# A change to a kernel

A Trainium2 kernel in Tile for eight cores. Each change is traced through the code before it is run; then its result is given, and at the end why.

## The inputs

From the reference program:

~~~python
kernel_name = 'mk_decoder_preln_d1_seqx_r4_de38f0'
~~~

The reference program's inputs, by name, type and shape, before any split over the cores:

~~~text
x: bfloat16 [2, 1024, 256]
ctx_768: bfloat16 [2, 64, 192]
L0_attn_Wq: bfloat16 [256, 256]
L0_attn_Wk: bfloat16 [256, 256]
L0_attn_Wv: bfloat16 [256, 256]
L0_attn_Wo: bfloat16 [256, 256]
L0_attn_W_down_kv: bfloat16 [256, 64]
L0_attn_W_up_k: bfloat16 [64, 256]
L0_attn_W_up_v: bfloat16 [64, 256]
L0_xattn_q_w: bfloat16 [256, 256]
L0_xattn_q_b: bfloat16 [256]
L0_xattn_kv_w: bfloat16 [192, 512]
L0_xattn_kv_b: bfloat16 [512]
L0_xattn_proj_w: bfloat16 [256, 256]
L0_xattn_proj_b: bfloat16 [256]
L0_ffn_Wr: bfloat16 [256, 16]
L0_ffn_Wg: bfloat16 [16, 256, 128]
L0_ffn_Wu: bfloat16 [16, 256, 128]
L0_ffn_Wd: bfloat16 [16, 128, 256]
L0_ffn_Sg: bfloat16 [256, 256]
L0_ffn_Su: bfloat16 [256, 256]
L0_ffn_Sd: bfloat16 [256, 256]
~~~

## The kernel

This version passes the check below.

~~~python
import ml_dtypes
import numpy as np
import concourse.bass as bass
from concourse import mybir
from concourse.libnrt import PhysicalAddress, get_dma_mask_from_physical, logical_to_physical_core_id
ACT = mybir.ActivationFunctionType
ALU = mybir.AluOpType
AX = mybir.AxisListType
F32 = mybir.dt.float32
BF = mybir.dt.bfloat16
F16 = mybir.dt.float16
U32 = mybir.dt.uint32
RATE = 0.01 * 0.01
SHIFT = 30.0
EPS = 1e-5
def input_shard_spec():
    return {"x": ("core_a", None, None), "ctx_768": ("core_a", None, None)}
def _tables():
    j = np.arange(1024, dtype=np.float64)
    f = np.zeros((4, 2, 1152), np.float64)
    for r in range(4):
        up = (j + 256 * r < 1024).astype(np.float64)
        up[:256] = 1.0
        f[r, 0, :1024] = up * np.exp(-RATE * j)
        f[r, 1, :1024] = (1 - up) * np.exp(RATE * (j - 1024))
        f[r, 1, 1024:] = np.exp(RATE * j[:128])
    f = np.broadcast_to(f[:, None, :, None, :], (4, 4, 2, 16, 1152)).reshape(4, 128, 1152)
    i = np.arange(256, dtype=np.float64)
    sg = np.exp(RATE * np.stack([i, -i])) / 16.0
    g = np.zeros((4, 2, 16, 2, 4, 128))
    for h in range(4):
        for pm in range(2):
            g[h, pm, :, :, h, :] = sg[pm].reshape(2, 128)
    k = np.arange(128)
    m = np.minimum(1.0, np.exp(2 * RATE * (k[:, None] - k[None, :])))
    maskk = np.zeros((8, 16, 8, 64))
    for h in range(8):
        maskk[h, :, h, :] = 1
    maskv = np.zeros((2, 64, 2, 17))
    for h in range(2):
        maskv[h, :, h, :] = 1
    sel = np.zeros((128, 8, 2, 64))
    for h in range(16):
        sel[h, h // 2, h % 2, :] = -1
    f32 = lambda a, *s: np.ascontiguousarray(a.reshape(*s), dtype=np.float32)
    return (
        f32(f, 512, 1152),
        f32(g, 128, 1024),
        f32(m, 128, 128),
        f32(maskk, 128, 512),
        f32(maskv, 128, 34),
        np.ascontiguousarray(sel.reshape(128, 1024)).astype(ml_dtypes.bfloat16),
        np.eye(128, dtype=np.float16),
        np.eye(128).astype(ml_dtypes.bfloat16),
        np.broadcast_to(np.arange(16, dtype=np.float32), (128, 16)).copy(),
    )
def kernel(tc, ins, outs):
    nc = tc.nc
    out = outs[0]
    V, S, G, T, SP = nc.vector, nc.scalar, nc.gpsimd, nc.tensor, nc.sync
    ftab, gtab, mtab, mkt, mvt, selt, idt, idbt, iot = [
        nc.inline_tensor(a, name=f"tab{n}") for n, a in enumerate(_tables())
    ]
    from contextlib import ExitStack
    with ExitStack() as es:
        cp = es.enter_context(tc.tile_pool(name="const", bufs=1))
        wp = es.enter_context(tc.tile_pool(name="work", bufs=2))
        pp_ = es.enter_context(tc.tile_pool(name="probs", bufs=4))
        ps_s = es.enter_context(tc.tile_pool(name="ps_s", bufs=2, space=bass.MemoryType.PSUM))
        ps_o = es.enter_context(tc.tile_pool(name="ps_o", bufs=1, space=bass.MemoryType.PSUM))
        ps_m = es.enter_context(tc.tile_pool(name="ps_m", bufs=2, space=bass.MemoryType.PSUM))
        def ctile(shape, dt, name):
            return cp.tile(shape, dt, name=name, tag=name)
        def mps(shape, dt=F32):
            return ps_m.tile(shape, dt, name="mps", tag="mps")
        x = ins["x"]
        pid = SP.partition_id()
        r4 = SP.snap(pid % 4)
        xr = [ctile([128, 2, 256], BF, f"xr{p}") for p in range(4)]
        fac = ctile([128, 1152], F32, "fac")
        def load_x(p):
            SP.dma_start(
                out=xr[p][:],
                in_=x[0, bass.ds(((r4 + p) % 4) * 256, 256), :].rearrange("(t p) d -> p t d", p=128),
            )
        def load(eng, shape, src, name, dt=BF):
            t = ctile(shape, dt, name)
            eng.dma_start(out=t[:], in_=src)
            return t
        load_x(0)
        wk = load(S, [128, 2, 256], ins["L0_attn_Wk"].rearrange("(p j) n -> p j n", j=2), "wk")
        wv = load(S, [128, 2, 256], ins["L0_attn_Wv"].rearrange("(p j) n -> p j n", j=2), "wv")
        wq = load(SP, [128, 2, 256], ins["L0_attn_Wq"].rearrange("(p j) n -> p j n", j=2), "wq")
        ident = load(S, [128, 128], idt[:, :], "ident", F16)
        wd_ = load(S, [128, 2, 64], ins["L0_attn_W_down_kv"].rearrange("(m p) c -> p m c", p=128), "wdn")
        gt = ctile([128, 2, 4, 128], F32, "gt")
        gv = gtab.rearrange("p (t h q) -> p t h q", t=2, h=4)
        SP.dma_start(out=gt[:, 0], in_=gv[:, 0])
        wup = ctile([128, 2, 256], BF, "wup")
        G.memset(wup[:], 0.0)
        SP.dma_start(out=wup[0:64, 0, :], in_=ins["L0_attn_W_up_k"][:, :])
        SP.dma_start(out=wup[0:64, 1, :], in_=ins["L0_attn_W_up_v"][:, :])
        SP.dma_start(out=fac[:], in_=ftab[bass.ds(r4 * 128, 128), :])
        for p in range(1, 4):
            load_x(p)
        mt = load(SP, [128, 128], mtab[:, :], "mt", F32)
        SP.dma_start(out=gt[:, 1], in_=gv[:, 1])
        identb = load(SP, [128, 128], idbt[:, :], "identb", BF)
        ctx = load(SP, [64, 192], ins["ctx_768"][0], "ctx")
        kvw = ctile([128, 2, 512], BF, "kvw")
        G.memset(kvw[:], 0.0)
        SP.dma_start(out=kvw[:, 0, :], in_=ins["L0_xattn_kv_w"][0:128, :])
        SP.dma_start(out=kvw[0:64, 1, :], in_=ins["L0_xattn_kv_w"][128:192, :])
        brow = ctile([128, 4, 256], BF, "brow")
        G.memset(brow[:], 0.0)
        SP.dma_start(out=brow[0:1, 0, :], in_=ins["L0_xattn_q_b"][:].unsqueeze(0))
        SP.dma_start(out=brow[0:1, 1:3, :], in_=ins["L0_xattn_kv_b"][:].unsqueeze(0).rearrange("o (a n) -> o a n", a=2))
        SP.dma_start(out=brow[0:1, 3, :], in_=ins["L0_xattn_proj_b"][:].unsqueeze(0))
        wo = load(SP, [128, 2, 256], ins["L0_attn_Wo"].rearrange("(c p) n -> p c n", p=128), "wo")
        qw = load(SP, [128, 2, 256], ins["L0_xattn_q_w"].rearrange("(p j) n -> p j n", j=2), "qw")
        pw = load(SP, [128, 2, 256], ins["L0_xattn_proj_w"].rearrange("(c p) n -> p c n", p=128), "pw")
        mk = load(SP, [128, 512], mkt[:, :], "mk", F32)
        mv_ = load(SP, [128, 34], mvt[:, :], "mv", F32)
        sel = load(SP, [128, 8, 128], selt.rearrange("p (a b) -> p a b", a=8), "sel", BF)
        iota = load(SP, [128, 16], iot[:, :], "iota", F32)
        wr = load(SP, [128, 2, 16], ins["L0_ffn_Wr"].rearrange("(p j) e -> p j e", j=2), "wr")
        sgw = load(SP, [128, 2, 256], ins["L0_ffn_Sg"].rearrange("(p j) n -> p j n", j=2), "sgw")
        suw = load(SP, [128, 2, 256], ins["L0_ffn_Su"].rearrange("(p j) n -> p j n", j=2), "suw")
        sdw = load(SP, [128, 2, 256], ins["L0_ffn_Sd"].rearrange("(c p) n -> p c n", p=128), "sdw")
        wg, wu, wd = [], [], []
        for q in range(4):
            es4 = slice(4 * q, 4 * q + 4)
            wg.append(load(SP, [128, 4, 2, 128], ins["L0_ffn_Wg"][es4].rearrange("e (p j) n -> p e j n", j=2), f"wg{q}"))
            wu.append(load(SP, [128, 4, 2, 128], ins["L0_ffn_Wu"][es4].rearrange("e (p j) n -> p e j n", j=2), f"wu{q}"))
            wd.append(load(SP, [128, 4, 256], ins["L0_ffn_Wd"][es4].rearrange("e f n -> f e n"), f"wd{q}"))
        mhalf = ctile([128, 2], F32, "mhalf")
        V.memset(mhalf[:], -0.5)
        zer = ctile([128, 272], F16, "zer")
        G.memset(zer[:], 0.0)
        ones = ctile([128, 128], F16, "ones")
        G.memset(ones[:], 1.0)
        nshift = ctile([128, 1], F32, "nshift")
        V.memset(nshift[:], -SHIFT)
        vaug = ctile([128, 8, 16, 17], F16, "vaug")
        G.memset(vaug[:], 1.0)
        wkd = ctile([128, 2, 128], F16, "wkd")
        G.memset(wkd[:], 0.0)
        mpad = [ctile([128, 128], BF, f"mpad{t}") for t in range(2)]
        for t in range(2):
            G.memset(mpad[t][:], 0.0)
        wqd = ctile([128, 2, 16, 2, 16], BF, "wqd")
        wupd = ctile([128, 16, 2, 16], BF, "wupd")
        for j in range(2):
            G.tensor_copy(out=wqd[:, j], in_=wq[:, j].rearrange("p (h d) -> p h d", d=16).unsqueeze(2).to_broadcast([128, 16, 2, 16]))
        G.tensor_copy(out=wupd[:], in_=wup[:, 0].rearrange("p (h d) -> p h d", d=16).unsqueeze(2).to_broadcast([128, 16, 2, 16]))
        wkv = ctile([128, 2, 256], F16, "wkv")
        V.tensor_add(out=wkv[:], in0=wk[:], in1=wv[:])
        wkvT = ctile([128, 2, 2, 128], F16, "wkvT")
        tp = mps([128, 2, 2, 128], F16)
        for m in range(2):
            for j in range(2):
                T.transpose(tp[:, m, j, :], wkv[:, j, m * 128 : (m + 1) * 128], ident[:])
        S.copy(out=wkvT[:], in_=tp[:])
        wps = mps([128, 2, 64])
        for j in range(2):
            for m in range(2):
                T.matmul(wps[:, j, :], wkvT[:, m, j, :], wd_[:, m, :], start=(m == 0), stop=(m == 1))
        S.copy(out=wkd[:, :, 0:64], in_=wps[:])
        def layernorm_T(src, n, eng, tag):
            st = wp.tile([128, n, 6], F32, name="st", tag="st" + tag)
            mv = wp.tile([128, n, 2], F32, name="mvv", tag="mvv" + tag)
            for i in range(n):
                V.bn_stats(out=st[:, i, :], in_=src[i])
            for i in range(n):
                V.bn_aggr(out=mv[:, i, :], in_=st[:, i, :])
            ve = wp.tile([128, n], F32, name="ve", tag="ve" + tag)
            V.tensor_scalar(out=ve[:], in0=mv[:, :, 1], scalar1=EPS, scalar2=None, op0=ALU.add)
            rs = wp.tile([128, n], F32, name="rs", tag="rs" + tag)
            G.tensor_tensor(out=rs[:], in0=ve[:], in1=mhalf[:, 0:n], op=ALU.pow)
            xh = wp.tile([128, n, 256], F16, name="xh", tag="xh" + tag)
            for i in range(n):
                V.tensor_scalar(out=xh[:, i, :], in0=src[i], scalar1=mv[:, i, 0:1], scalar2=rs[:, i : i + 1], op0=ALU.subtract, op1=ALU.mult)
            tp = mps([128, 2, n * 128], F16)
            for i in range(n):
                for j in range(2):
                    T.transpose(tp[:, j, i * 128 : (i + 1) * 128], xh[:, i, :].rearrange("p (d j) -> p j d", j=2)[:, j, :], ident[:])
            return tp
        xT = [ctile([128, 2, 256], F16, f"xT{p}") for p in range(4)]
        lat = [ctile([128, 256], F16, f"lat{p}") for p in range(4)]
        k2 = [ctile([128, 4, 256], F16, f"k2_{p}") for p in range(4)]
        k2b = ctile([128, 4, 128], F16, "k2b")
        qbd = [[ctile([128, 4, 128], F16, f"qbd{t}_{g}") for g in range(4)] for t in range(2)]
        def make_q(t):
            for g in range(4):
                qp = mps([128, 128])
                for j in range(2):
                    T.matmul(qp[:], wqd[:, j, 4 * g : 4 * g + 4].rearrange("p h a d -> p (h a d)"), xT[0][:, j, t * 128 : (t + 1) * 128], start=(j == 0), stop=(j == 1))
                V.tensor_tensor(out=qbd[t][g][:], in0=qp[:].unsqueeze(1).to_broadcast([128, 4, 128]), in1=gt[:, t], op=ALU.mult)
        def make_kv(p):
            tp = layernorm_T([xr[p][:, 0, :], xr[p][:, 1, :]], 2, V, "a")
            V.tensor_copy(out=xT[p][:], in_=tp[:])
            if p == 0:
                make_q(0)
            lp = mps([128, 256])
            for j in range(2):
                T.matmul(lp[:], wkd[:, j, :], xT[p][:, j, :], start=(j == 0), stop=(j == 1))
            V.tensor_copy(out=lat[p][:], in_=lp[:])
            for gh in range(2):
                kp = mps([128, 2, 256])
                for gi in range(2):
                    g = 2 * gh + gi
                    T.matmul(kp[:, gi, :], wupd[:, 4 * g : 4 * g + 4].rearrange("p h a d -> p (h a d)"), lat[p][:])
                V.tensor_tensor(out=k2[p][:, 2 * gh : 2 * gh + 2, :], in0=kp[:], in1=fac[:, p * 256 : (p + 1) * 256].unsqueeze(1).to_broadcast([128, 2, 256]), op=ALU.mult)
                if p == 0:
                    V.tensor_tensor(out=k2b[:, 2 * gh : 2 * gh + 2, :], in0=kp[:, :, 0:128], in1=fac[:, 1024:1152].unsqueeze(1).to_broadcast([128, 2, 128]), op=ALU.mult)
            vp = mps([128, 2, 256])
            for t in range(2):
                T.matmul(vp[:, t, :], lat[p][:, t * 128 : (t + 1) * 128], wup[:, 1, :])
            V.tensor_copy(out=vaug[:, 2 * p : 2 * p + 2, :, 0:16], in_=vp[:].rearrange("p t (h d) -> p t h d", d=16))
        o_ps = {}
        def open_o(t):
            o = ps_o.tile([128, 16, 17], F32, name=f"o{t}", tag=f"o{t}")
            T.matmul(o[:].rearrange("p h d -> p (h d)"), zer[:, 0:128], zer[:], start=True, stop=False, skip_group_check=True)
            o_ps[t] = o
        def attn(t, kt, last):
            for half in range(2):
                s = ps_s.tile([128, 2, 512], F32, name="s", tag="s")
                for gi in range(2):
                    g = 2 * half + gi
                    lhs = k2b[:, g, :] if (t == 1 and kt == 0) else k2[kt // 2][:, g, (kt % 2) * 128 : (kt % 2) * 128 + 128]
                    T.matmul(s[:, gi, :], lhs, qbd[t][g][:].rearrange("p h q -> p (h q)"))
                src = s[:].rearrange("p a n -> p (a n)")
                if kt == t:
                    sd = wp.tile([128, 1024], F32, name="sd", tag="sd")
                    V.tensor_tensor(out=sd[:].rearrange("p (h q) -> p h q", q=128), in0=s[:].rearrange("p a (h q) -> p (a h) q", q=128), in1=mt[:].unsqueeze(1).to_broadcast([128, 8, 128]), op=ALU.mult)
                    src = sd[:]
                pr = pp_.tile([128, 8, 128], BF, name="pr", tag="pr")
                S.activation(out=pr[:].rearrange("p h q -> p (h q)"), in_=src, func=ACT.Exp, bias=nshift[:])
                for hh in range(8):
                    h = half * 8 + hh
                    T.matmul(o_ps[t][:, h, :], pr[:, hh, :], vaug[:, kt, h, :], start=False, stop=last, skip_group_check=True)
        def normalise(o, t, name):
            rl = wp.tile([128, 16], F32, name="rl", tag="rl")
            V.reciprocal(out=rl[:], in_=o[:, :, 16])
            on = wp.tile([128, 256], F16, name="on", tag="on")
            V.tensor_tensor(out=on[:].rearrange("p (h d) -> p h d", d=16), in0=o[:, :, 0:16], in1=rl[:].unsqueeze(2).to_broadcast([128, 16, 16]), op=ALU.mult)
            tp = mps([128, 2, 128], F16)
            for c in range(2):
                T.transpose(tp[:, c, :], on[:, c * 128 : (c + 1) * 128], ident[:])
            oT = wp.tile([128, 2, 128], F16, name="oT", tag="oT")
            V.tensor_copy(out=oT[:], in_=tp[:])
            return oT
        kbd = ctile([128, 2, 512], F16, "kbd")
        vbd = ctile([128, 8, 34], F16, "vbd")
        def cross_prep():
            ctp = mps([128, 2, 64], BF)
            T.transpose(ctp[:, 0, :], ctx[:, 0:128], identb[0:64, 0:64])
            T.transpose(ctp[0:64, 1, :], ctx[:, 128:192], identb[0:64, 0:64])
            cT = ctile([128, 2, 2, 64], BF, "cT")
            G.memset(cT[:], 0.0)
            for a in range(2):
                V.tensor_copy(out=cT[:, 0, a, :], in_=ctp[:, 0, :])
                V.tensor_copy(out=cT[0:64, 1, a, :], in_=ctp[0:64, 1, :])
            for gg in range(2):
                kp = mps([128, 64])
                for c in range(2):
                    T.matmul(kp[:], kvw[:, c, gg * 128 : (gg + 1) * 128], cT[:, c, 0, :], start=(c == 0), stop=False)
                T.matmul(kp[:], brow[:, 1, gg * 128 : (gg + 1) * 128], ones[:, 0:64], start=False, stop=True)
                V.tensor_tensor(out=kbd[:, gg].rearrange("p (h k) -> p h k", k=64), in0=kp[:].unsqueeze(1).to_broadcast([128, 8, 64]), in1=mk[:].rearrange("p (h k) -> p h k", k=64), op=ALU.mult)
            vp = mps([128, 256])
            for c in range(2):
                T.matmul(vp[:], cT[:, c].rearrange("p a k -> p (a k)"), kvw[:, c, 256:512], start=(c == 0), stop=False)
            T.matmul(vp[:], ones[:], brow[:, 2, :], start=False, stop=True)
            v5 = vbd[:].rearrange("p a (b d) -> p a b d", d=17)
            for pr in range(8):
                V.tensor_tensor(out=v5[:, pr, :, 0:16], in0=vp[:, pr * 32 : (pr + 1) * 32].rearrange("p (b d) -> p b d", d=16), in1=mv_[:].rearrange("p (b d) -> p b d", d=17)[:, :, 0:16], op=ALU.mult)
                V.tensor_copy(out=v5[:, pr, :, 16:17], in_=mv_[:].rearrange("p (b d) -> p b d", d=17)[:, :, 16:17])
        x2 = [ctile([128, 256], F32, f"x2_{t}") for t in range(2)]
        xT3 = [ctile([128, 2, 128], F16, f"xT3_{t}") for t in range(2)]
        cw = [ctile([128, 16], F16, f"cw{t}") for t in range(2)]
        def chain(t):
            oT = normalise(o_ps[t], t, "a")
            ap = mps([128, 256])
            for c in range(2):
                T.matmul(ap[:], oT[:, c, :], wo[:, c, :], start=(c == 0), stop=(c == 1))
            x1 = wp.tile([128, 256], F32, name="x1", tag="x1")
            V.tensor_tensor(out=x1[:], in0=ap[:], in1=xr[0][:, t, :], op=ALU.add)
            tp = layernorm_T([x1[:]], 1, V, "b")
            x2T = wp.tile([128, 2, 128], F16, name="x2T", tag="x2T")
            V.tensor_copy(out=x2T[:], in_=tp[:])
            qp = mps([128, 2, 128])
            for gg in range(2):
                for j in range(2):
                    T.matmul(qp[:, gg, :], qw[:, j, gg * 128 : (gg + 1) * 128], x2T[:, j, :], start=(j == 0), stop=False)
                T.matmul(qp[:, gg, :], brow[:, 0, gg * 128 : (gg + 1) * 128], ones[:], start=False, stop=True)
            q2 = wp.tile([128, 2, 128], F16, name="q2", tag="q2")
            V.tensor_scalar(out=q2[:], in0=qp[:], scalar1=0.25, scalar2=None, op0=ALU.mult)
            for gg in range(2):
                sn = mps([128, 8, 64])
                T.matmul(sn[:].rearrange("p h k -> p (h k)"), q2[:, gg, :], kbd[:, gg, :])
                V.tensor_reduce(out=mpad[t][:, gg * 8 : gg * 8 + 8], in_=sn[:], axis=AX.X, op=ALU.max)
            mtp = mps([128, 128], BF)
            T.transpose(mtp[:], mpad[t][:], identb[:])
            mT = wp.tile([128, 128], BF, name="mT", tag="mT")
            V.tensor_copy(out=mT[:], in_=mtp[:])
            p2 = wp.tile([128, 8, 128], BF, name="p2", tag="p2")
            for gg in range(2):
                st = mps([128, 4, 128])
                for a in range(4):
                    T.matmul(st[:, a, :], kbd[:, gg, a * 128 : (a + 1) * 128], q2[:, gg, :], start=True, stop=False)
                    T.matmul(st[:, a, :], sel[:, gg * 4 + a, :], mT[:], start=False, stop=True)
                S.activation(out=p2[:, gg * 4 : gg * 4 + 4, :], in_=st[:], func=ACT.Exp)
            o2 = mps([128, 16, 17])
            for a in range(8):
                T.matmul(o2[:, 2 * a : 2 * a + 2, :].rearrange("p h d -> p (h d)"), p2[:, a, :], vbd[:, a, :])
            oT2 = normalise(o2, t, "b")
            pp = mps([128, 256])
            for c in range(2):
                T.matmul(pp[:], oT2[:, c, :], pw[:, c, :], start=(c == 0), stop=False)
            T.matmul(pp[:], ones[:], brow[:, 3, :], start=False, stop=True)
            V.tensor_tensor(out=x2[t][:], in0=pp[:], in1=x1[:], op=ALU.add)
            tp = layernorm_T([x2[t][:]], 1, V, "c")
            V.tensor_copy(out=xT3[t][:], in_=tp[:])
            rp = mps([128, 16])
            for j in range(2):
                T.matmul(rp[:], xT3[t][:, j, :], wr[:, j, :], start=(j == 0), stop=(j == 1))
            lg = wp.tile([128, 16], F32, name="lg", tag="lg")
            V.tensor_copy(out=lg[:], in_=rp[:])
            m8 = wp.tile([128, 8], F32, name="m8", tag="m8")
            V.max(out=m8[:], in_=lg[:])
            i8 = wp.tile([128, 8], U32, name="i8", tag="i8")
            V.max_index(out=i8[:], in_max=m8[:], in_values=lg[:])
            i8f = wp.tile([128, 2], F32, name="i8f", tag="i8f")
            V.tensor_copy(out=i8f[:], in_=i8[:, 0:2])
            nm = wp.tile([128, 1], F32, name="nm", tag="nm")
            V.tensor_scalar(out=nm[:], in0=m8[:, 0:1], scalar1=-1.0, scalar2=None, op0=ALU.mult)
            ex = wp.tile([128, 16], F32, name="ex", tag="ex")
            sm = wp.tile([128, 1], F32, name="sm", tag="sm")
            S.activation(out=ex[:], in_=lg[:], func=ACT.Exp, bias=nm[:], accum_out=sm[:])
            rsm = wp.tile([128, 1], F32, name="rsm", tag="rsm")
            V.reciprocal(out=rsm[:], in_=sm[:])
            s0 = wp.tile([128, 16], F32, name="s0", tag="s0")
            V.tensor_scalar(out=s0[:], in0=iota[:], scalar1=i8f[:, 0:1], scalar2=None, op0=ALU.is_equal)
            s1 = wp.tile([128, 16], F32, name="s1", tag="s1")
            V.scalar_tensor_tensor(out=s1[:], in0=iota[:], scalar=i8f[:, 1:2], in1=s0[:], op0=ALU.is_equal, op1=ALU.add)
            V.scalar_tensor_tensor(out=cw[t][:], in0=ex[:], scalar=rsm[:], in1=s1[:], op0=ALU.mult, op1=ALU.mult)
        ot = [ctile([128, 256], BF, f"ot{t}") for t in range(2)]
        def ffn(t):
            y = ps_o.tile([128, 256], F32, name=f"y{t}", tag=f"o{t}")
            nu = 0
            for grp in [4, 0, 1, 2, 3]:
                n = 2 if grp == 4 else 4
                gp = mps([128, n, 128])
                up = mps([128, n, 128])
                for e in range(n):
                    for dst, wa, sa in ((gp, wg, sgw), (up, wu, suw)):
                        for j in range(2):
                            lhs = sa[:, j, e * 128 : (e + 1) * 128] if grp == 4 else wa[grp][:, e, j, :]
                            T.matmul(dst[:, e, :], lhs, xT3[t][:, j, :], start=(j == 0), stop=(j == 1))
                th = wp.tile([128, n, 128], F16, name="th", tag="th")
                S.activation(out=th[:], in_=gp[:], func=ACT.Tanh, scale=0.5)
                us = wp.tile([128, n, 128], BF, name="us", tag="us")
                S.activation(out=us[:], in_=up[:], func=ACT.Copy, scale=0.5)
                h1 = wp.tile([128, n, 128], BF, name="h1", tag="h1")
                V.scalar_tensor_tensor(out=h1[:], in0=th[:], scalar=1.0, in1=gp[:], op0=ALU.add, op1=ALU.mult)
                h2 = wp.tile([128, n, 128], BF, name="h2", tag="h2")
                G.tensor_tensor(out=h2[:], in0=h1[:], in1=us[:], op=ALU.mult)
                if grp != 4:
                    cb = mps([128, n, 128])
                    for e in range(n):
                        T.matmul(cb[:, e, :], cw[t][:, grp * 4 + e : grp * 4 + e + 1].to_broadcast([128, 128]), ident[:])
                    h3 = wp.tile([128, n, 128], BF, name="h3", tag="h3")
                    V.tensor_tensor(out=h3[:], in0=h2[:], in1=cb[:], op=ALU.mult)
                    h2 = h3
                for e in range(n):
                    rhs = sdw[:, e, :] if grp == 4 else wd[grp][:, e, :]
                    T.matmul(y[:], h2[:, e, :], rhs, start=(nu == 0), stop=(nu == 17))
                    nu += 1
            V.tensor_tensor(out=ot[t][:], in0=y[:], in1=x2[t][:], op=ALU.add)
        every = [ctile([128, 8, 256], BF, f"every{t}") for t in range(2)]
        ov = out.rearrange("b (r t p) d -> p t (b r) d", t=2, p=128)
        def send(cc, t):
            recv = cc.sems[t]
            for arm in tc.SwitchCoreId([mybir.EngineType.Pool, mybir.EngineType.SP], n=512):
                me = arm.logical % 8
                if me == 0:
                    cc.wait_entry_barrier(synchronizes=[every[t][:]])
                    inc = 0
                    for r in range(1, 8):
                        ph = logical_to_physical_core_id(arm.logical + r, arm.node_id_4, trn_type="TRN2")
                        inc += bin(get_dma_mask_from_physical(ph, int(arm) % 128)).count("1")
                    SP.dma_start(out=ov[:, t, 0, :], in_=ot[t][:])
                    cc.wait_inc(recv, inc, acquire=[every[t][:]])
                    SP.dma_start(out=ov[:, t, 1:8, :], in_=every[t][:, 1:8, :])
                else:
                    ph = logical_to_physical_core_id(arm.logical - me, arm.node_id_4, trn_type="TRN2")
                    pa = PhysicalAddress.from_phys(ph, node_id=arm.node_id_4)
                    cc.remote_dma(
                        every[t][:, me, :], ot[t][:], remote_sem=recv, pid=pa.pnc, routing_id=pa.rid,
                        dma_engine_mask=get_dma_mask_from_physical(int(arm) % 128, ph),
                    )
        with tc.collective(replica_groups=[list(range(8))], shared_outs=[e[:] for e in every], sems=2) as cc:
            make_kv(0)
            open_o(0)
            for kt in (1, 0):
                attn(0, kt, False)
            for p in range(1, 4):
                make_kv(p)
                for kt in (2 * p, 2 * p + 1):
                    attn(0, kt, kt == 7)
            make_q(1)
            open_o(1)
            for kt in range(8):
                attn(1, kt, kt == 7)
            cross_prep()
            chain(0)
            ffn(0)
            send(cc, 0)
            chain(1)
            ffn(1)
            send(cc, 1)
~~~

## The check

Each version is built for the chip and then run in the instruction-level simulator with its race detector on. The run must end, and the outputs must be finite and agree with the reference within bounds. A version can fail by a data race, a semaphore race, a deadlock, NaN or inf, wrong values, a read of memory that it has not written, or a refusal by the build. The simulator fills memory that was never written with NaN and refuses most reads of bytes that still belong to an earlier tile. Tile gives a tile its slot at its first write; tiles of one tag take their slots in the order in which the code first writes them, while other ready work may be reordered; a deadlock over slots is found when the kernel is built.

## Change 1, to the kernel above

~~~diff
--- before.py
+++ after.py
@@ -17,48 +17,43 @@
     return {"x": ("core_a", None, None), "ctx_768": ("core_a", None, None)}
 def _tables():
     j = np.arange(1024, dtype=np.float64)
-    f = np.zeros((4, 2, 1152), np.float64)
+    f = np.zeros((4, 128, 1160), np.float64)
     for r in range(4):
         up = (j + 256 * r < 1024).astype(np.float64)
         up[:256] = 1.0
-        f[r, 0, :1024] = up * np.exp(-RATE * j)
-        f[r, 1, :1024] = (1 - up) * np.exp(RATE * (j - 1024))
-        f[r, 1, 1024:] = np.exp(RATE * j[:128])
-    f = np.broadcast_to(f[:, None, :, None, :], (4, 4, 2, 16, 1152)).reshape(4, 128, 1152)
+        plus = up * np.exp(-RATE * j)
+        minus = (1 - up) * np.exp(RATE * (j - 1024))
+        cols = np.r_[0:256, 392:1160]
+        f[r, :64, cols] = plus[:, None]
+        f[r, 64:, cols] = minus[:, None]
+        f[r, 64:, 256:384] = np.exp(RATE * j[:128])
+        f[r, :, 384:392] = (1.0 / (plus + minus)).reshape(8, 128).T
     i = np.arange(256, dtype=np.float64)
     sg = np.exp(RATE * np.stack([i, -i])) / 16.0
-    g = np.zeros((4, 2, 16, 2, 4, 128))
-    for h in range(4):
-        for pm in range(2):
-            g[h, pm, :, :, h, :] = sg[pm].reshape(2, 128)
+    g = np.repeat(sg, 64, axis=0)
     k = np.arange(128)
-    m = np.minimum(1.0, np.exp(2 * RATE * (k[:, None] - k[None, :])))
-    maskk = np.zeros((8, 16, 8, 64))
-    for h in range(8):
-        maskk[h, :, h, :] = 1
-    maskv = np.zeros((2, 64, 2, 17))
-    for h in range(2):
-        maskv[h, :, h, :] = 1
+    small = np.zeros((128, 154))
+    small[:, 0:128] = np.minimum(1.0, np.exp(2 * RATE * (k[:, None] - k[None, :])))
+    small[k, 128 + k // 16] = 1
+    small[k, 136 + k // 64] = 1
+    small[:, 138:154] = np.arange(16)
     sel = np.zeros((128, 8, 2, 64))
     for h in range(16):
         sel[h, h // 2, h % 2, :] = -1
     f32 = lambda a, *s: np.ascontiguousarray(a.reshape(*s), dtype=np.float32)
     return (
-        f32(f, 512, 1152),
-        f32(g, 128, 1024),
-        f32(m, 128, 128),
-        f32(maskk, 128, 512),
-        f32(maskv, 128, 34),
+        f32(f, 512, 1160),
+        f32(g, 128, 256),
+        f32(small, 128, 154),
         np.ascontiguousarray(sel.reshape(128, 1024)).astype(ml_dtypes.bfloat16),
         np.eye(128, dtype=np.float16),
         np.eye(128).astype(ml_dtypes.bfloat16),
-        np.broadcast_to(np.arange(16, dtype=np.float32), (128, 16)).copy(),
     )
 def kernel(tc, ins, outs):
     nc = tc.nc
     out = outs[0]
     V, S, G, T, SP = nc.vector, nc.scalar, nc.gpsimd, nc.tensor, nc.sync
-    ftab, gtab, mtab, mkt, mvt, selt, idt, idbt, iot = [
+    ftab, gtab, stab, selt, idt, idbt = [
         nc.inline_tensor(a, name=f"tab{n}") for n, a in enumerate(_tables())
     ]
     from contextlib import ExitStack
@@ -77,7 +72,6 @@
         pid = SP.partition_id()
         r4 = SP.snap(pid % 4)
         xr = [ctile([128, 2, 256], BF, f"xr{p}") for p in range(4)]
-        fac = ctile([128, 1152], F32, "fac")
         def load_x(p):
             SP.dma_start(
                 out=xr[p][:],
@@ -87,42 +81,35 @@
             t = ctile(shape, dt, name)
             eng.dma_start(out=t[:], in_=src)
             return t
+        wupk = ctile([128, 256], BF, "wupk")
+        wupv = ctile([128, 256], BF, "wupv")
+        fac = ctile([128, 1160], F32, "fac")
         load_x(0)
+        ident = load(S, [128, 128], idt[:, :], "ident", F16)
+        S.dma_start(out=wupk[0:64, :], in_=ins["L0_attn_W_up_k"][:, :])
+        wq = load(S, [128, 2, 256], ins["L0_attn_Wq"].rearrange("(p j) n -> p j n", j=2), "wq")
         wk = load(S, [128, 2, 256], ins["L0_attn_Wk"].rearrange("(p j) n -> p j n", j=2), "wk")
         wv = load(S, [128, 2, 256], ins["L0_attn_Wv"].rearrange("(p j) n -> p j n", j=2), "wv")
-        wq = load(SP, [128, 2, 256], ins["L0_attn_Wq"].rearrange("(p j) n -> p j n", j=2), "wq")
-        ident = load(S, [128, 128], idt[:, :], "ident", F16)
         wd_ = load(S, [128, 2, 64], ins["L0_attn_W_down_kv"].rearrange("(m p) c -> p m c", p=128), "wdn")
-        gt = ctile([128, 2, 4, 128], F32, "gt")
-        gv = gtab.rearrange("p (t h q) -> p t h q", t=2, h=4)
-        SP.dma_start(out=gt[:, 0], in_=gv[:, 0])
-        wup = ctile([128, 2, 256], BF, "wup")
-        G.memset(wup[:], 0.0)
-        SP.dma_start(out=wup[0:64, 0, :], in_=ins["L0_attn_W_up_k"][:, :])
-        SP.dma_start(out=wup[0:64, 1, :], in_=ins["L0_attn_W_up_v"][:, :])
-        SP.dma_start(out=fac[:], in_=ftab[bass.ds(r4 * 128, 128), :])
+        small = load(SP, [128, 154], stab[:, :], "small", F32)
+        mt, mk, mv_, iota = small[:, 0:128], small[:, 128:136], small[:, 136:138], small[:, 138:154]
+        gt = load(SP, [128, 256], gtab[:, :], "gt", F32)
+        SP.dma_start(out=fac[:, 0:392], in_=ftab[bass.ds(r4 * 128, 128), 0:392])
+        SP.dma_start(out=wupv[0:64, :], in_=ins["L0_attn_W_up_v"][:, :])
+        SP.dma_start(out=wupv[64:128, :], in_=ins["L0_attn_W_up_v"][:, :])
         for p in range(1, 4):
             load_x(p)
-        mt = load(SP, [128, 128], mtab[:, :], "mt", F32)
-        SP.dma_start(out=gt[:, 1], in_=gv[:, 1])
+        SP.dma_start(out=fac[:, 392:1160], in_=ftab[bass.ds(r4 * 128, 128), 392:1160])
         identb = load(SP, [128, 128], idbt[:, :], "identb", BF)
         ctx = load(SP, [64, 192], ins["ctx_768"][0], "ctx")
         kvw = ctile([128, 2, 512], BF, "kvw")
-        G.memset(kvw[:], 0.0)
         SP.dma_start(out=kvw[:, 0, :], in_=ins["L0_xattn_kv_w"][0:128, :])
         SP.dma_start(out=kvw[0:64, 1, :], in_=ins["L0_xattn_kv_w"][128:192, :])
         brow = ctile([128, 4, 256], BF, "brow")
-        G.memset(brow[:], 0.0)
-        SP.dma_start(out=brow[0:1, 0, :], in_=ins["L0_xattn_q_b"][:].unsqueeze(0))
-        SP.dma_start(out=brow[0:1, 1:3, :], in_=ins["L0_xattn_kv_b"][:].unsqueeze(0).rearrange("o (a n) -> o a n", a=2))
-        SP.dma_start(out=brow[0:1, 3, :], in_=ins["L0_xattn_proj_b"][:].unsqueeze(0))
         wo = load(SP, [128, 2, 256], ins["L0_attn_Wo"].rearrange("(c p) n -> p c n", p=128), "wo")
         qw = load(SP, [128, 2, 256], ins["L0_xattn_q_w"].rearrange("(p j) n -> p j n", j=2), "qw")
         pw = load(SP, [128, 2, 256], ins["L0_xattn_proj_w"].rearrange("(c p) n -> p c n", p=128), "pw")
-        mk = load(SP, [128, 512], mkt[:, :], "mk", F32)
-        mv_ = load(SP, [128, 34], mvt[:, :], "mv", F32)
         sel = load(SP, [128, 8, 128], selt.rearrange("p (a b) -> p a b", a=8), "sel", BF)
-        iota = load(SP, [128, 16], iot[:, :], "iota", F32)
         wr = load(SP, [128, 2, 16], ins["L0_ffn_Wr"].rearrange("(p j) e -> p j e", j=2), "wr")
         sgw = load(SP, [128, 2, 256], ins["L0_ffn_Sg"].rearrange("(p j) n -> p j n", j=2), "sgw")
         suw = load(SP, [128, 2, 256], ins["L0_ffn_Su"].rearrange("(p j) n -> p j n", j=2), "suw")
@@ -135,37 +122,45 @@
             wd.append(load(SP, [128, 4, 256], ins["L0_ffn_Wd"][es4].rearrange("e f n -> f e n"), f"wd{q}"))
         mhalf = ctile([128, 2], F32, "mhalf")
         V.memset(mhalf[:], -0.5)
+        warm = ctile([128, 2], F32, "warm")
+        V.memset(warm[:], 1.0)
+        G.tensor_tensor(out=warm[:], in0=warm[:], in1=mhalf[:], op=ALU.pow)
+        V.memset(wupk[64:128, :], 0.0)
+        vaug = ctile([128, 8, 16, 17], F16, "vaug")
+        V.memset(vaug[:, :, :, 16:17], 1.0)
         zer = ctile([128, 272], F16, "zer")
-        G.memset(zer[:], 0.0)
-        ones = ctile([128, 128], F16, "ones")
-        G.memset(ones[:], 1.0)
-        nshift = ctile([128, 1], F32, "nshift")
-        V.memset(nshift[:], -SHIFT)
-        vaug = ctile([128, 8, 16, 17], F16, "vaug")
-        G.memset(vaug[:], 1.0)
-        wkd = ctile([128, 2, 128], F16, "wkd")
-        G.memset(wkd[:], 0.0)
-        mpad = [ctile([128, 128], BF, f"mpad{t}") for t in range(2)]
-        for t in range(2):
-            G.memset(mpad[t][:], 0.0)
-        wqd = ctile([128, 2, 16, 2, 16], BF, "wqd")
-        wupd = ctile([128, 16, 2, 16], BF, "wupd")
-        for j in range(2):
-            G.tensor_copy(out=wqd[:, j], in_=wq[:, j].rearrange("p (h d) -> p h d", d=16).unsqueeze(2).to_broadcast([128, 16, 2, 16]))
-        G.tensor_copy(out=wupd[:], in_=wup[:, 0].rearrange("p (h d) -> p h d", d=16).unsqueeze(2).to_broadcast([128, 16, 2, 16]))
-        wkv = ctile([128, 2, 256], F16, "wkv")
-        V.tensor_add(out=wkv[:], in0=wk[:], in1=wv[:])
+        V.memset(zer[:], 0.0)
+        upT = mps([128, 2, 64])
+        for c in range(2):
+            T.matmul(upT[:, c, :], wupk[:, c * 128 : (c + 1) * 128], ident[:, 0:64])
+        bd = ctile([128, 2, 8, 64], F16, "bd")
+        for c in range(2):
+            V.tensor_tensor(out=bd[:, c], in0=upT[:, c, :].unsqueeze(1).to_broadcast([128, 8, 64]), in1=mk.unsqueeze(2).to_broadcast([128, 8, 64]), op=ALU.mult)
+        wqT = ctile([128, 2, 2, 128], F16, "wqT")
+        tp = mps([128, 2, 2, 128])
+        for c in range(2):
+            for j in range(2):
+                T.matmul(tp[:, c, j, :], wq[:, j, c * 128 : (c + 1) * 128], ident[:])
+        S.copy(out=wqT[:], in_=tp[:])
         wkvT = ctile([128, 2, 2, 128], F16, "wkvT")
-        tp = mps([128, 2, 2, 128], F16)
+        tp = mps([128, 2, 2, 128])
         for m in range(2):
             for j in range(2):
-                T.transpose(tp[:, m, j, :], wkv[:, j, m * 128 : (m + 1) * 128], ident[:])
+                T.matmul(tp[:, m, j, :], wk[:, j, m * 128 : (m + 1) * 128], ident[:], start=True, stop=False)
+                T.matmul(tp[:, m, j, :], wv[:, j, m * 128 : (m + 1) * 128], ident[:], start=False, stop=True)
         S.copy(out=wkvT[:], in_=tp[:])
+        mq = ctile([128, 2, 2, 8, 64], F16, "mq")
+        for c in range(2):
+            mp = ps_s.tile([128, 2, 512], F32, name="s", tag="s")
+            for j in range(2):
+                T.matmul(mp[:, j, :], wqT[:, c, j, :], bd[:, c].rearrange("p h c -> p (h c)"))
+            (V.tensor_copy if c else S.copy)(out=mq[:, :, c].rearrange("p j h c -> p j (h c)"), in_=mp[:])
+        wkd = ctile([128, 2, 64], F16, "wkd")
         wps = mps([128, 2, 64])
         for j in range(2):
             for m in range(2):
                 T.matmul(wps[:, j, :], wkvT[:, m, j, :], wd_[:, m, :], start=(m == 0), stop=(m == 1))
-        S.copy(out=wkd[:, :, 0:64], in_=wps[:])
+        S.copy(out=wkd[:], in_=wps[:])
         def layernorm_T(src, n, eng, tag):
             st = wp.tile([128, n, 6], F32, name="st", tag="st" + tag)
             mv = wp.tile([128, n, 2], F32, name="mvv", tag="mvv" + tag)
@@ -187,36 +182,37 @@
             return tp
         xT = [ctile([128, 2, 256], F16, f"xT{p}") for p in range(4)]
         lat = [ctile([128, 256], F16, f"lat{p}") for p in range(4)]
-        k2 = [ctile([128, 4, 256], F16, f"k2_{p}") for p in range(4)]
-        k2b = ctile([128, 4, 128], F16, "k2b")
-        qbd = [[ctile([128, 4, 128], F16, f"qbd{t}_{g}") for g in range(4)] for t in range(2)]
+        latb = ctile([128, 128], F16, "latb")
+        qa = [ctile([128, 16, 128], F16, f"qa{t}") for t in range(2)]
         def make_q(t):
             for g in range(4):
-                qp = mps([128, 128])
-                for j in range(2):
-                    T.matmul(qp[:], wqd[:, j, 4 * g : 4 * g + 4].rearrange("p h a d -> p (h a d)"), xT[0][:, j, t * 128 : (t + 1) * 128], start=(j == 0), stop=(j == 1))
-                V.tensor_tensor(out=qbd[t][g][:], in0=qp[:].unsqueeze(1).to_broadcast([128, 4, 128]), in1=gt[:, t], op=ALU.mult)
+                qp = mps([128, 4, 128])
+                for hh in range(4):
+                    h = 4 * g + hh
+                    for j in range(2):
+                        T.matmul(qp[:, hh, :], mq[:, j, h // 8, h % 8, :].unsqueeze(1).to_broadcast([128, 2, 64]), xT[0][:, j, t * 128 : (t + 1) * 128], start=(j == 0), stop=(j == 1))
+                V.tensor_tensor(out=qa[t][:, 4 * g : 4 * g + 4, :], in0=qp[:], in1=gt[:, t * 128 : (t + 1) * 128].unsqueeze(1).to_broadcast([128, 4, 128]), op=ALU.mult)
         def make_kv(p):
             tp = layernorm_T([xr[p][:, 0, :], xr[p][:, 1, :]], 2, V, "a")
-            V.tensor_copy(out=xT[p][:], in_=tp[:])
+            if p == 0:
+                S.copy(out=xT[p][:, 0, :], in_=tp[:, 0, :])
+                V.tensor_copy(out=xT[p][:, 1, :], in_=tp[:, 1, :])
+            else:
+                V.tensor_copy(out=xT[p][:], in_=tp[:])
+            lp = mps([128, 256])
+            for j in range(2):
+                T.matmul(lp[:], wkd[:, j, :].unsqueeze(1).to_broadcast([128, 2, 64]), xT[p][:, j, :], start=(j == 0), stop=(j == 1))
+            c0 = 0 if p == 0 else 392 + (p - 1) * 256
+            V.tensor_tensor(out=lat[p][:], in0=lp[:], in1=fac[:, c0 : c0 + 256], op=ALU.mult)
             if p == 0:
                 make_q(0)
-            lp = mps([128, 256])
-            for j in range(2):
-                T.matmul(lp[:], wkd[:, j, :], xT[p][:, j, :], start=(j == 0), stop=(j == 1))
-            V.tensor_copy(out=lat[p][:], in_=lp[:])
-            for gh in range(2):
-                kp = mps([128, 2, 256])
-                for gi in range(2):
-                    g = 2 * gh + gi
-                    T.matmul(kp[:, gi, :], wupd[:, 4 * g : 4 * g + 4].rearrange("p h a d -> p (h a d)"), lat[p][:])
-                V.tensor_tensor(out=k2[p][:, 2 * gh : 2 * gh + 2, :], in0=kp[:], in1=fac[:, p * 256 : (p + 1) * 256].unsqueeze(1).to_broadcast([128, 2, 256]), op=ALU.mult)
-                if p == 0:
-                    V.tensor_tensor(out=k2b[:, 2 * gh : 2 * gh + 2, :], in0=kp[:, :, 0:128], in1=fac[:, 1024:1152].unsqueeze(1).to_broadcast([128, 2, 128]), op=ALU.mult)
+                V.tensor_tensor(out=latb[:], in0=lp[:, 0:128], in1=fac[:, 256:384], op=ALU.mult)
             vp = mps([128, 2, 256])
             for t in range(2):
-                T.matmul(vp[:, t, :], lat[p][:, t * 128 : (t + 1) * 128], wup[:, 1, :])
-            V.tensor_copy(out=vaug[:, 2 * p : 2 * p + 2, :, 0:16], in_=vp[:].rearrange("p t (h d) -> p t h d", d=16))
+                T.matmul(vp[:, t, :], lat[p][:, t * 128 : (t + 1) * 128], wupv[:])
+            for t in range(2):
+                kt = 2 * p + t
+                V.tensor_scalar(out=vaug[:, kt, :, 0:16], in0=vp[:, t, :].rearrange("p (h d) -> p h d", d=16), scalar1=fac[:, 384 + kt : 385 + kt], scalar2=None, op0=ALU.mult)
         o_ps = {}
         def open_o(t):
             o = ps_o.tile([128, 16, 17], F32, name=f"o{t}", tag=f"o{t}")
@@ -227,15 +223,15 @@
                 s = ps_s.tile([128, 2, 512], F32, name="s", tag="s")
                 for gi in range(2):
                     g = 2 * half + gi
-                    lhs = k2b[:, g, :] if (t == 1 and kt == 0) else k2[kt // 2][:, g, (kt % 2) * 128 : (kt % 2) * 128 + 128]
-                    T.matmul(s[:, gi, :], lhs, qbd[t][g][:].rearrange("p h q -> p (h q)"))
+                    lhs = latb[:] if (t == 1 and kt == 0) else lat[kt // 2][:, (kt % 2) * 128 : (kt % 2) * 128 + 128]
+                    T.matmul(s[:, gi, :], lhs, qa[t][:, 4 * g : 4 * g + 4, :].rearrange("p h q -> p (h q)"))
                 src = s[:].rearrange("p a n -> p (a n)")
                 if kt == t:
                     sd = wp.tile([128, 1024], F32, name="sd", tag="sd")
-                    V.tensor_tensor(out=sd[:].rearrange("p (h q) -> p h q", q=128), in0=s[:].rearrange("p a (h q) -> p (a h) q", q=128), in1=mt[:].unsqueeze(1).to_broadcast([128, 8, 128]), op=ALU.mult)
+                    V.tensor_tensor(out=sd[:].rearrange("p (h q) -> p h q", q=128), in0=s[:].rearrange("p a (h q) -> p (a h) q", q=128), in1=mt.unsqueeze(1).to_broadcast([128, 8, 128]), op=ALU.mult)
                     src = sd[:]
                 pr = pp_.tile([128, 8, 128], BF, name="pr", tag="pr")
-                S.activation(out=pr[:].rearrange("p h q -> p (h q)"), in_=src, func=ACT.Exp, bias=nshift[:])
+                S.activation(out=pr[:].rearrange("p h q -> p (h q)"), in_=src, func=ACT.Exp, bias=-SHIFT)
                 for hh in range(8):
                     h = half * 8 + hh
                     T.matmul(o_ps[t][:, h, :], pr[:, hh, :], vaug[:, kt, h, :], start=False, stop=last, skip_group_check=True)
@@ -252,29 +248,39 @@
             return oT
         kbd = ctile([128, 2, 512], F16, "kbd")
         vbd = ctile([128, 8, 34], F16, "vbd")
+        brow_ld = [(0, ins["L0_xattn_q_b"][:].unsqueeze(0)), (1, ins["L0_xattn_kv_b"][0:256].unsqueeze(0)), (2, ins["L0_xattn_kv_b"][256:512].unsqueeze(0)), (3, ins["L0_xattn_proj_b"][:].unsqueeze(0))]
+        mpad = [ctile([128, 128], BF, f"mpad{t}") for t in range(2)]
+        ones = ctile([128, 128], F16, "ones")
+        cT = ctile([128, 2, 2, 64], BF, "cT")
+        def more_consts():
+            G.memset(kvw[64:128, 1, :], 0.0)
+            G.memset(brow[:], 0.0)
+            for i, src in brow_ld:
+                SP.dma_start(out=brow[0:1, i, :], in_=src)
+            G.memset(ones[:], 1.0)
+            G.memset(cT[:], 0.0)
+            for t in range(2):
+                G.memset(mpad[t][:], 0.0)
         def cross_prep():
             ctp = mps([128, 2, 64], BF)
             T.transpose(ctp[:, 0, :], ctx[:, 0:128], identb[0:64, 0:64])
             T.transpose(ctp[0:64, 1, :], ctx[:, 128:192], identb[0:64, 0:64])
-            cT = ctile([128, 2, 2, 64], BF, "cT")
-            G.memset(cT[:], 0.0)
-            for a in range(2):
-                V.tensor_copy(out=cT[:, 0, a, :], in_=ctp[:, 0, :])
-                V.tensor_copy(out=cT[0:64, 1, a, :], in_=ctp[0:64, 1, :])
+            V.tensor_copy(out=cT[:, 0, :, :], in_=ctp[:, 0, :].unsqueeze(1).to_broadcast([128, 2, 64]))
+            V.tensor_copy(out=cT[0:64, 1, :, :], in_=ctp[0:64, 1, :].unsqueeze(1).to_broadcast([64, 2, 64]))
             for gg in range(2):
                 kp = mps([128, 64])
                 for c in range(2):
                     T.matmul(kp[:], kvw[:, c, gg * 128 : (gg + 1) * 128], cT[:, c, 0, :], start=(c == 0), stop=False)
                 T.matmul(kp[:], brow[:, 1, gg * 128 : (gg + 1) * 128], ones[:, 0:64], start=False, stop=True)
-                V.tensor_tensor(out=kbd[:, gg].rearrange("p (h k) -> p h k", k=64), in0=kp[:].unsqueeze(1).to_broadcast([128, 8, 64]), in1=mk[:].rearrange("p (h k) -> p h k", k=64), op=ALU.mult)
+                V.tensor_tensor(out=kbd[:, gg].rearrange("p (h k) -> p h k", k=64), in0=kp[:].unsqueeze(1).to_broadcast([128, 8, 64]), in1=mk.unsqueeze(2).to_broadcast([128, 8, 64]), op=ALU.mult)
             vp = mps([128, 256])
             for c in range(2):
                 T.matmul(vp[:], cT[:, c].rearrange("p a k -> p (a k)"), kvw[:, c, 256:512], start=(c == 0), stop=False)
             T.matmul(vp[:], ones[:], brow[:, 2, :], start=False, stop=True)
             v5 = vbd[:].rearrange("p a (b d) -> p a b d", d=17)
-            for pr in range(8):
-                V.tensor_tensor(out=v5[:, pr, :, 0:16], in0=vp[:, pr * 32 : (pr + 1) * 32].rearrange("p (b d) -> p b d", d=16), in1=mv_[:].rearrange("p (b d) -> p b d", d=17)[:, :, 0:16], op=ALU.mult)
-                V.tensor_copy(out=v5[:, pr, :, 16:17], in_=mv_[:].rearrange("p (b d) -> p b d", d=17)[:, :, 16:17])
+            for b in range(2):
+                V.tensor_scalar(out=v5[:, :, b, 0:16], in0=vp[:].rearrange("p (a b d) -> p a b d", b=2, d=16)[:, :, b, :], scalar1=mv_[:, b : b + 1], scalar2=None, op0=ALU.mult)
+                V.tensor_copy(out=v5[:, :, b, 16:17], in_=mv_[:, b : b + 1].unsqueeze(1).to_broadcast([128, 8, 1]))
         x2 = [ctile([128, 256], F32, f"x2_{t}") for t in range(2)]
         xT3 = [ctile([128, 2, 128], F16, f"xT3_{t}") for t in range(2)]
         cw = [ctile([128, 16], F16, f"cw{t}") for t in range(2)]
@@ -340,40 +346,52 @@
             rsm = wp.tile([128, 1], F32, name="rsm", tag="rsm")
             V.reciprocal(out=rsm[:], in_=sm[:])
             s0 = wp.tile([128, 16], F32, name="s0", tag="s0")
-            V.tensor_scalar(out=s0[:], in0=iota[:], scalar1=i8f[:, 0:1], scalar2=None, op0=ALU.is_equal)
+            V.tensor_scalar(out=s0[:], in0=iota, scalar1=i8f[:, 0:1], scalar2=None, op0=ALU.is_equal)
             s1 = wp.tile([128, 16], F32, name="s1", tag="s1")
-            V.scalar_tensor_tensor(out=s1[:], in0=iota[:], scalar=i8f[:, 1:2], in1=s0[:], op0=ALU.is_equal, op1=ALU.add)
+            V.scalar_tensor_tensor(out=s1[:], in0=iota, scalar=i8f[:, 1:2], in1=s0[:], op0=ALU.is_equal, op1=ALU.add)
             V.scalar_tensor_tensor(out=cw[t][:], in0=ex[:], scalar=rsm[:], in1=s1[:], op0=ALU.mult, op1=ALU.mult)
         ot = [ctile([128, 256], BF, f"ot{t}") for t in range(2)]
+        cbs = [ctile([128, 16, 128], F16, f"cbs{t}") for t in range(2)]
+        def cbcast(t):
+            for grp in range(4):
+                cb = mps([128, 4, 128])
+                for e in range(4):
+                    T.matmul(cb[:, e, :], cw[t][:, grp * 4 + e : grp * 4 + e + 1].to_broadcast([128, 128]), ident[:])
+                (S.copy if t and grp % 2 else V.tensor_copy)(out=cbs[t][:, 4 * grp : 4 * grp + 4, :], in_=cb[:])
         def ffn(t):
             y = ps_o.tile([128, 256], F32, name=f"y{t}", tag=f"o{t}")
             nu = 0
-            for grp in [4, 0, 1, 2, 3]:
-                n = 2 if grp == 4 else 4
-                gp = mps([128, n, 128])
-                up = mps([128, n, 128])
-                for e in range(n):
-                    for dst, wa, sa in ((gp, wg, sgw), (up, wu, suw)):
+            per = 4 if t else 2
+            groups = [None] + [list(range(b, b + per)) for b in range(0, 16, per)]
+            for grp in groups:
+                n = 2 if grp is None else per
+                if t:
+                    gu = ps_s.tile([128, 2, 4, 128], F32, name="s", tag="s")[:, :, 0:n, :]
+                else:
+                    gu = mps([128, 2, n, 128])
+                gp, up = gu[:, 0], gu[:, 1]
+                for dst, wa, sa in ((gp, wg, sgw), (up, wu, suw)):
+                    for e in range(n):
                         for j in range(2):
-                            lhs = sa[:, j, e * 128 : (e + 1) * 128] if grp == 4 else wa[grp][:, e, j, :]
+                            lhs = sa[:, j, e * 128 : (e + 1) * 128] if grp is None else wa[grp[e] // 4][:, grp[e] % 4, j, :]
                             T.matmul(dst[:, e, :], lhs, xT3[t][:, j, :], start=(j == 0), stop=(j == 1))
                 th = wp.tile([128, n, 128], F16, name="th", tag="th")
-                S.activation(out=th[:], in_=gp[:], func=ACT.Tanh, scale=0.5)
+                S.activation(out=th[:], in_=gp, func=ACT.Tanh, scale=0.5)
+                h1 = wp.tile([128, n, 128], BF, name="h1", tag="h1")
+                V.scalar_tensor_tensor(out=h1[:], in0=th[:], scalar=1.0, in1=gp, op0=ALU.add, op1=ALU.mult)
                 us = wp.tile([128, n, 128], BF, name="us", tag="us")
-                S.activation(out=us[:], in_=up[:], func=ACT.Copy, scale=0.5)
-                h1 = wp.tile([128, n, 128], BF, name="h1", tag="h1")
-                V.scalar_tensor_tensor(out=h1[:], in0=th[:], scalar=1.0, in1=gp[:], op0=ALU.add, op1=ALU.mult)
+                if grp is None or t:
+                    S.activation(out=us[:], in_=up, func=ACT.Copy, scale=0.5)
+                    if grp is not None:
+                        uc = wp.tile([128, n, 128], BF, name="uc", tag="uc")
+                        V.tensor_tensor(out=uc[:], in0=us[:], in1=cbs[t][:, grp[0] : grp[0] + n, :], op=ALU.mult)
+                        us = uc
+                else:
+                    V.scalar_tensor_tensor(out=us[:], in0=up, scalar=0.5, in1=cbs[t][:, grp[0] : grp[0] + n, :], op0=ALU.mult, op1=ALU.mult)
                 h2 = wp.tile([128, n, 128], BF, name="h2", tag="h2")
-                G.tensor_tensor(out=h2[:], in0=h1[:], in1=us[:], op=ALU.mult)
-                if grp != 4:
-                    cb = mps([128, n, 128])
-                    for e in range(n):
-                        T.matmul(cb[:, e, :], cw[t][:, grp * 4 + e : grp * 4 + e + 1].to_broadcast([128, 128]), ident[:])
-                    h3 = wp.tile([128, n, 128], BF, name="h3", tag="h3")
-                    V.tensor_tensor(out=h3[:], in0=h2[:], in1=cb[:], op=ALU.mult)
-                    h2 = h3
+                (V if t else G).tensor_tensor(out=h2[:], in0=h1[:], in1=us[:], op=ALU.mult)
                 for e in range(n):
-                    rhs = sdw[:, e, :] if grp == 4 else wd[grp][:, e, :]
+                    rhs = sdw[:, e, :] if grp is None else wd[grp[e] // 4][:, grp[e] % 4, :]
                     T.matmul(y[:], h2[:, e, :], rhs, start=(nu == 0), stop=(nu == 17))
                     nu += 1
             V.tensor_tensor(out=ot[t][:], in0=y[:], in1=x2[t][:], op=ALU.add)
@@ -404,18 +422,21 @@
             open_o(0)
             for kt in (1, 0):
                 attn(0, kt, False)
+            more_consts()
             for p in range(1, 4):
                 make_kv(p)
                 for kt in (2 * p, 2 * p + 1):
                     attn(0, kt, kt == 7)
             make_q(1)
+            cross_prep()
+            chain(0)
+            cbcast(0)
+            ffn(0)
             open_o(1)
             for kt in range(8):
                 attn(1, kt, kt == 7)
-            cross_prep()
-            chain(0)
-            ffn(0)
+            chain(1)
+            cbcast(1)
+            ffn(1)
             send(cc, 0)
-            chain(1)
-            ffn(1)
             send(cc, 1)
~~~

### Trace

1. The hunks in order.
 - Tables: `f` becomes (4,128,1160); `g` is (128,256); `small` is (128,154) and holds mask, head mask, half mask and iota; six tables are unpacked.
 - Loads: `wupk`/`wupv` replace `wup`; `fac` arrives in two DMAs; some memsets move.
 - Preparation: `bd`, `wqT`, `mq` and a 64-column `wkd` are new; `mq` borrows PSUM tag `s`.
 - `make_q`/`make_kv`: `qa`, scaled `lat` and `latb` replace `qbd`, `k2` and `k2b`.
 - `attn`: operands change, and the bias becomes `-SHIFT`.
 - `more_consts`, `cross_prep`: memsets, mask forms and bias DMAs.
 - `cbcast`/`ffn`: `cbs` in SBUF; `gu` in `mps` or in `s`.
 - Main order: `chain(0)`/`ffn(0)` go before `open_o(1)`; both sends go last.

2. Do the table shapes fit? In `f[r, :64, cols] = plus[:, None]` the integer and the array are separated by a slice, so the target is (1024,64), and (1024,1) broadcasts. `cols` has 256+768 = 1024 entries. The reciprocal, `reshape(8, 128).T`, is (128,8), matching columns 384:392. Rows 0–63 of columns 256:384 stay zero, as the old `k2b` plus rows were. `plus + minus` is never zero: exactly one branch is active per j. The unpacking order matches the return order. Closed.

3. Who writes the new operands before they are read? `wupk[0:64]` comes by DMA and `wupk[64:128]` by `V.memset(wupk[64:128, :], 0.0)`. Both halves of `wupv` come by DMA. `fac[:, 0:392]` serves `c0 = 0`, `latb` and the scalars 384..391. For p=1, `c0` = 392; for p=3, 904:1160. `vaug[..., 16:17]` is set to 1 and 0:16 is written for every `kt` before its attention. `kvw[64:128, 1]`, `brow`, `ones`, `cT` and `mpad` are filled in `more_consts()`, which is traced before `cross_prep()`. `brow` is zeroed before its four row DMAs in program order, so Tile orders those writes. `nshift`, `wup`, `wqd`, `wupd` and `k2` have no remaining reader.

4. Is the algebra of the folded query right? `upT[:, c, :]` is the transpose of `wupk[0:64, c*128:...]`, 128 × 64. `bd[m, c, h, :]` keeps rows with m//16 == h, through `small[k, 128 + k // 16] = 1`. `wqT[:, c, j, :]` has the query column on partitions, so `mp[:, j, :]` is, per head, Wq_h times Wup_h transposed: [128, 512]. Head h reads `mq[:, j, h // 8, h % 8, :]`, repeated twice to give 128 output rows. `gt` rows 0–63 carry exp(RATE·i)/16 and rows 64–127 exp(-RATE·i)/16. The score sums 64 plus products and 64 minus products, and one set is zero for every key. For t=1, kt=0, `latb` has only minus rows. The diagonal still goes through `mt`. Same formula.

5. Does value scaling cancel? `lat` rows are lp·plus and lp·minus. With `wupv` duplicated, `vp` equals (plus+minus)·v. Token t*128+partition is tile `kt = 2 * p + t`, and `fac[:, 384 + kt]` holds its reciprocal at that partition. Cancels. All factors are close to one, so F16 loses little.

6. Do PSUM accumulation groups survive? In `wkvT` each (m, j) group is a start matmul followed at once by its finishing matmul; earlier groups in the bank are finished. The Trainium skill's PSUM page says `first_mm` clears bits, not data, so earlier results stay. The `gu` tile at t=0 holds gp and up in one bank, 2·2·128·4 = 2048 bytes; its two-matmul groups are also closed one after another. `mps` tiles of 512 fp32 fit one bank. Banks: `s` 2·2, `o0`/`o1` 2, `mps` 2, total 8. No growth.

7. Does any same-bank access collide? At p=0, `S.copy` reads `tp[:, 0, :]` and `V.tensor_copy` reads `tp[:, 1, :]` in one bank. In `ffn(0)`'s shared group, S copies `up` while V may read `gp` in one bank. The PSUM page says even two reads by different engines collide. Each pair lies in a single tile, and Tile serialises same-bank accesses of two engines within a tensor. Closed.

8. Can slots deadlock? In `make_kv(0)` `lp` stays live across four `qp` tiles, because `latb` reads it after `make_q(0)`. `mps` has two slots: `lp` holds one, and `qp` tiles take the other in turn, each freed by its own multiply into `qa`. The `latb` multiply needs only `lp` and `fac`, so it is also ready independently. In `ffn(0)` one `gu` per group replaces gp, up and cb. `y0` reuses `o0` after `normalise`; `y1` reuses `o1` after `chain(1)`. In `ffn(1)`, `gu` tiles of `s` come after the last attention scores, with readers on S and V only. No cycle appears.

9. Are the FFN indices right? For t=0, per=2: None plus eight pairs gives 2+16 = 18 units, so `nu == 17` is last. For t=1, per=4: None plus four quads gives the same 18. Expert 13 uses `wg[3][:, 1]` and `cbs` column block 13. At t=0, `us` = 0.5·up·cb; at t=1, `uc` = us·cb. The product with h1 equals the old h3 up to rounding. The shared group has no cb, as before. Each V instruction takes at most one PSUM tensor, and `G.tensor_tensor` reads only SBUF.

10. Are the cross-attention masks kept? `mv_[:, b : b + 1]` is 1 where p//64 == b; `vp` viewed as (a b d) gives head 2a+b. The 17th columns receive the mask. `cT[64:128, 1]` stays zero from the memset, and `kvw[64:128, 1]` is zero too.

11. Is `bias=-SHIFT` legal? The Trainium skill's ScalarE page says scale and bias may be immediates or [128,1] pointers. Whether this builder lowers an arbitrary float bias is not printed, so some doubt remains. Is the stationary operand `to_broadcast([128, 2, 64])` legal? Its partitions come from dim 0, and the later dims are 2 (step 0) by 64, 128 columns in total, matching the output's 128 partitions. No printed line refuses it. The mixing of BF and F16 operands already occurs with `brow` and `ones`.

12. Does SBUF grow too much? `cbs` adds 8 KiB, `mq` 4, `bd` 2, `wqT` 1 and `uc` 2; `k2`, `k2b`, `wqd`, `wupd`, most of `gt` and `mk` go away. There is no net growth.

13. Do the sends still match? `send(cc, 0)` and `send(cc, 1)` keep their order and their own semaphores `cc.sems[t]`; `ot[0]` is written by `ffn(0)` and not rewritten. Deferring the first send changes only time.

14. Weighing: no certain fault was found. The riskiest new read is `latb`'s late read of `lp`, closed by step 8: the `qp` tiles can use the other slot. The residual doubt is a build refusal of the float bias or the 3-D stationary operand. Forecast: it passes.

Verdict before the run: it passes the check (chance of passing: 80 in 100).

### Result

The version was refused by the build.

~~~text
AssertionError: matmul: the stationary operand (lhsT) lowers to [[128, 128], [0, 2], [1, 64]], which must be a [K, M] pattern with exactly one free dimension (got 3 dims including the partition dim); slice or rearrange lhsT so its free dims merge (the compiler back end: "RHS AP can only have one free dimension")
~~~

## Trying a fix

The message refuses a stationary operand [[128, 128], [0, 2], [1, 64]]: 128 partitions with a row of 128 elements, then a step-0 repeat and a run of 64. A row of 128 is `wkd`, now [128, 2, 64], so the refused read is `wkd[:, j, :].unsqueeze(1).to_broadcast([128, 2, 64])` in the `lp` matmul. Steps 0 and 1 cannot merge into one free dimension. Step 11 asked about this form and let it through. `make_q` has the same slip: `mq[:, j, h // 8, h % 8, :]` is repeated the same way. One repair is to supply 128 adjacent stored columns, the 64 twice. Storing both copies during the PSUM evacuation needs no new matmul and keeps the folded query. Putting the c index of `mq` first lets j and head merge in those copies.

~~~diff
--- before.py
+++ after.py
@@ -150,16 +150,18 @@
                 T.matmul(tp[:, m, j, :], wv[:, j, m * 128 : (m + 1) * 128], ident[:], start=False, stop=True)
         S.copy(out=wkvT[:], in_=tp[:])
-        mq = ctile([128, 2, 2, 8, 64], F16, "mq")
+        mq = ctile([128, 2, 16, 2, 64], F16, "mq")
         for c in range(2):
             mp = ps_s.tile([128, 2, 512], F32, name="s", tag="s")
             for j in range(2):
                 T.matmul(mp[:, j, :], wqT[:, c, j, :], bd[:, c].rearrange("p h c -> p (h c)"))
-            (V.tensor_copy if c else S.copy)(out=mq[:, :, c].rearrange("p j h c -> p j (h c)"), in_=mp[:])
-        wkd = ctile([128, 2, 64], F16, "wkd")
+            for a in range(2):
+                (V.tensor_copy if c else S.copy)(out=mq[:, c, :, a, :], in_=mp[:].rearrange("p j (h c) -> p (j h) c", c=64))
+        wkd = ctile([128, 2, 2, 64], F16, "wkd")
         wps = mps([128, 2, 64])
         for j in range(2):
             for m in range(2):
                 T.matmul(wps[:, j, :], wkvT[:, m, j, :], wd_[:, m, :], start=(m == 0), stop=(m == 1))
-        S.copy(out=wkd[:], in_=wps[:])
+        for a in range(2):
+            S.copy(out=wkd[:, :, a, :], in_=wps[:])
         def layernorm_T(src, n, eng, tag):
             st = wp.tile([128, n, 6], F32, name="st", tag="st" + tag)
@@ -191,5 +193,5 @@
                     h = 4 * g + hh
                     for j in range(2):
-                        T.matmul(qp[:, hh, :], mq[:, j, h // 8, h % 8, :].unsqueeze(1).to_broadcast([128, 2, 64]), xT[0][:, j, t * 128 : (t + 1) * 128], start=(j == 0), stop=(j == 1))
+                        T.matmul(qp[:, hh, :], mq[:, h // 8, 8 * j + h % 8].rearrange("p a c -> p (a c)"), xT[0][:, j, t * 128 : (t + 1) * 128], start=(j == 0), stop=(j == 1))
                 V.tensor_tensor(out=qa[t][:, 4 * g : 4 * g + 4, :], in0=qp[:], in1=gt[:, t * 128 : (t + 1) * 128].unsqueeze(1).to_broadcast([128, 4, 128]), op=ALU.mult)
         def make_kv(p):
@@ -202,5 +204,5 @@
             lp = mps([128, 256])
             for j in range(2):
-                T.matmul(lp[:], wkd[:, j, :].unsqueeze(1).to_broadcast([128, 2, 64]), xT[p][:, j, :], start=(j == 0), stop=(j == 1))
+                T.matmul(lp[:], wkd[:, j].rearrange("p a c -> p (a c)"), xT[p][:, j, :], start=(j == 0), stop=(j == 1))
             c0 = 0 if p == 0 else 392 + (p - 1) * 256
             V.tensor_tensor(out=lat[p][:], in0=lp[:], in1=fac[:, c0 : c0 + 256], op=ALU.mult)
~~~

Both operands now lower to one contiguous run of 128 elements, with the 64 columns stored twice, so the products are those intended. `mq` grows from 4 to 8 KiB per partition and `wkd` by 256 bytes; PSUM is unchanged. The copies use two free dimensions. The main risk is a refusal that the first one hid, since `attn` with its float `bias=-SHIFT` is traced after the refused matmul. That risk keeps the chance moderate. Chance of passing: 70 in 100.

The patched version passed the check.

The pass confirms that the build accepts both flattened operands and that values and races stay within the check; the patched version was not run on a chip. The `mq` half was never tested alone, so its need is shown by the form of the line only. The patch cures the fault for the check and keeps the folded query. It gives up single storage: each result is copied out of PSUM twice. The feared refusal of `bias=-SHIFT` did not come.

## Why change 1 failed

The rule comes from the build's own message: a stationary operand is a [K, M] pattern, so everything after the partition dimension must merge into one step and count. Before the change the duplicates lay in memory, in `wqd` and `wupd`, and `rearrange("p h a d -> p (h a d)")` made them one run; the 128 columns of `wkd` were stored as well.

On a chip nothing can be said of this version, since no program was built.

On a chip. The build refuses this version, so no program exists and nothing reaches a chip.

The trace in hindsight. Step 11 asked the right question about `to_broadcast([128, 2, 64])` and answered it with "No printed line refuses it", that is, on the absence of a rule. It counted 2·64 = 128 columns but never tried to merge the two free dimensions.

The passing kernel held the contrast. Its repeated weights were materialised before use, and the one broadcast among its stationary operands, `cw[t][...].to_broadcast([128, 128])`, has a single free dimension of step 0.

Step 11's other doubt, the float bias, proved harmless: the patched version keeps `bias=-SHIFT` and passes. Step 14 called the late read of `lp` the riskiest new read; that read is unchanged in the patched version. It left the 3-D operand as a residual doubt and still forecast a pass, which was false.

To carry over. When a change gives a matmul a new view as its stationary operand, write out its [step, count] pairs and check that the free dimensions merge into one; a 0-step repeat outside a contiguous run of more than one element does not.
